# A change to a kernel

A Trainium2 kernel in raw Bass. Each change is traced through the code before it is run; then its result is given, and at the end why.

## The inputs

From the reference program:

~~~python
kernel_name = 'mk_dlrm_tower_d1_rec_r8_1a7abc'
~~~

The reference program's inputs, by name, type and shape:

~~~text
dense_ctx: float32 [512, 16]
ids: int32 [512, 39]
tbl_0: float32 [12500, 16]
tbl_1: float32 [12500, 16]
tbl_2: float32 [1250, 16]
tbl_3: float32 [1250, 16]
tbl_4: float32 [1000, 16]
tbl_5: float32 [1000, 16]
tbl_6: float32 [1250, 16]
tbl_7: float32 [125000, 16]
tbl_8: float32 [12500, 16]
tbl_9: float32 [1250, 16]
tbl_10: float32 [1250, 16]
tbl_11: float32 [1000, 16]
tbl_12: float32 [1250, 16]
tbl_13: float32 [1250, 16]
tbl_14: float32 [125000, 16]
tbl_15: float32 [1000, 16]
tbl_16: float32 [12500, 16]
tbl_17: float32 [1250, 16]
tbl_18: float32 [1250, 16]
tbl_19: float32 [125000, 16]
tbl_20: float32 [125000, 16]
tbl_21: float32 [1250, 16]
tbl_22: float32 [12500, 16]
tbl_23: float32 [12500, 16]
tbl_24: float32 [125000, 16]
tbl_25: float32 [12500, 16]
tbl_26: float32 [12500, 16]
tbl_27: float32 [12500, 16]
tbl_28: float32 [1250, 16]
tbl_29: float32 [125000, 16]
tbl_30: float32 [12500, 16]
tbl_31: float32 [125000, 16]
tbl_32: float32 [1000, 16]
tbl_33: float32 [1000, 16]
tbl_34: float32 [125000, 16]
tbl_35: float32 [1250, 16]
tbl_36: float32 [125000, 16]
tbl_37: float32 [125000, 16]
tbl_38: float32 [12500, 16]
W_top1: float32 [400, 512]
b_top1: float32 [512]
W_top2: float32 [512, 256]
b_top2: float32 [256]
W_top3: float32 [256, 1]
L0_rec_W0: float32 [128, 1521]
L0_rec_b0: float32 [128]
L0_rec_W1: float32 [128, 4992]
L0_rec_b1: float32 [128]
L0_rec_W2: float32 [128, 4992]
L0_rec_b2: float32 [128]
~~~

## The kernel

This version passes the check below.

~~~python
from contextlib import ExitStack
import numpy as np
import concourse.bass as bass
from concourse import mybir
F32 = mybir.dt.float32
F32R = mybir.dt.float32r
I32 = mybir.dt.int32
U32 = mybir.dt.uint32
ALU = mybir.AluOpType
ACT = mybir.ActivationFunctionType
AX = mybir.AxisListType
P = 128
B, F, D, H = 512, 39, 16, 128
FI, FO = 4, -(-F // 4)
FP = FI * FO
F1 = F + 1
CB = P // FI
COLS = CB * D
CHUNKS = B // CB
GB = P // D
GROUPS = CB // GB
R0 = F + 1
K0 = 3 * R0
T0 = (F // 2 + 1 + 2) // 3
COPIES = -(-(2 * R0 + F + 3 * T0) // F)
HID1, HID2, DENSE = 512, 256, 16
XT = 4
W1_PARTS = 3
C_FI, C_B, C_MASK = 0, FI, FI + CB
C_ID = C_MASK + GB
C_ALL = C_ID + P
JB = 4
OWNERS = "ADADAADADA"
BLOCKS = len(OWNERS)
HALF = BLOCKS // 2
NA, ND = OWNERS.count("A"), OWNERS.count("D")
NA0, ND0 = OWNERS[:HALF].count("A"), OWNERS[:HALF].count("D")
YA, YD = 3, 2
assert NA % YA == 0 and ND % YD == 0 and JB * BLOCKS >= F > JB * (BLOCKS - 1)
S_BIAS = JB * HALF
S_HALF = S_BIAS + 1
S_SUM = S_HALF + F - JB * HALF
SLOTS = S_SUM + 1
L0_TILES, L0_PRODS = 4, 2
L0_AFTER = ((0, 3), (0, 8), (1, 3), (1, 8), (2, 3), (2, 8), (3, 1))
LAY_AFTER, X0T_AFTER, G_AFTER = (0, 5), (1, 5), 6
DIAG_AFTER = {0: 0, 2: 1, 4: 2, 6: 3}
def fields_of(q):
    return range(JB * q, min(JB * q + JB, F))
def slot_of(q):
    return JB * q if q < HALF else S_HALF + JB * (q - HALF)
def uses_before(i, ring, x):
    if i >= ring:
        return T0 * x + i - ring + 1
    return 0 if isinstance(x, int) and x == 0 else T0 * (x - 1) + range(i, T0, ring)[-1] + 1
def wait_done(engine, semaphore, count):
    if not (isinstance(count, int) and count <= 0):
        engine.wait_ge(semaphore, count)
def build(nc, a):
    ctx = ExitStack()
    with ctx:
        def sb(name, shape, dt=F32):
            return ctx.enter_context(nc.sbuf_tensor(name, shape, dt))
        def ps(name, shape=(P, 512), dt=F32):
            return ctx.enter_context(nc.psum_tensor(name, list(shape), dt))
        def sem(name):
            return ctx.enter_context(nc.semaphore(name))
        const = sb("const", [P, C_ALL])
        rows = sb("rows", [P, CHUNKS, FO], I32)
        first_row = sb("first_row", [P, FO], I32)
        emb = sb("emb", [P, 2, FO * D])
        wide = sb("wide", [P, D, FP])
        x0 = sb("x0", [FP, COLS])
        x0t = sb("x0t", [P, XT, GROUPS * F1])
        w0 = sb("w0", [K0, T0, H])
        w1h = sb("w1h", [P, F * H], F32R)
        w1l = sb("w1l", [P, F * H], F32R)
        w2 = sb("w2", [P, F, H])
        x0a = sb("x0a", [K0, COLS])
        tiles = sb("tiles", [K0, L0_TILES, COLS])
        prod0 = sb("prod0", [K0, L0_PRODS, COLS])
        x1 = sb("x1", [P, COLS])
        x1h = sb("x1h", [P, COLS], F32R)
        x1l = sb("x1l", [P, COLS], F32R)
        prods = sb("prods", [P, SLOTS, H])
        x2t = sb("x2t", [P, GROUPS, H])
        diag = sb("diag", [P, 2, GB, F1])
        gram = sb("gram", [P, F1, B])
        z = sb("z", [P, 2, B])
        wt3 = sb("wt3", [P, HID2 // P])
        bias = sb("bias", [P, 2])
        bias2d = sb("bias2d", [P, 1])
        bt1 = sb("bt1", [P, HID1 // P])
        bt2 = sb("bt2", [P, HID2 // P])
        y = sb("y", [1, B])
        w0ab = gram[0:K0, 0:4, :].rearrange("p j b -> p (j b)")[:, 0:2 * T0 * H].rearrange("p (i n) -> p i n", i=2)
        after = prods[:, :, :].rearrange("p s h -> p (s h)")
        wt1 = after[:, 0:3 * HID1].rearrange("p (i n) -> p i n", i=3)
        wt2 = after[:, 3 * HID1:3 * HID1 + HID1 // P * HID2].rearrange("p (i n) -> p i n", i=HID1 // P)
        at = 3 * HID1 + HID1 // P * HID2
        wt1d, dense = after[0:DENSE, at:at + HID1], after[0:DENSE, at + HID1:at + HID1 + B]
        h1, h2 = gram[:, 0:4, :], gram[:, 4:6, :]
        scratch = nc.dram_tensor("x0_rows", (CHUNKS, COPIES * F, COLS), F32, kind="Internal").ap()
        acc0, misc, gps = ps("acc0"), ps("misc"), ps("gps")
        ya = [ps(f"ya{i}") for i in range(YA)]
        yd = [ps(f"yd{i}") for i in range(YD)]
        ids_in, const_in, w0_in, w1_in, w2_in = (sem(n) for n in ("ids_in", "const_in", "w0_in", "w1_in", "w2_in"))
        bias_in, mlp_in, out_done = sem("bias_in"), sem("mlp_in"), sem("out_done")
        gathered = [sem(f"gathered{i}") for i in range(2)]
        tile_in = [sem(f"tile_in{i}") for i in range(L0_TILES)]
        bias2d_ready = sem("bias2d_ready")
        w0_ready = sem("w0_ready")
        w1h_ready, w1_split = sem("w1h_ready"), sem("w1_split")
        rows_ready = sem("rows_ready")
        ones_ready = sem("ones_ready")
        wide_ready = sem("wide_ready")
        lay_done, x0_ready = sem("lay_done"), sem("x0_ready")
        scratch_in = sem("scratch_in")
        x0a_in = sem("x0a_in")
        prod0_ready, l0_done = sem("prod0_ready"), sem("l0_done")
        x1_ready = sem("x1_ready")
        x1h_front, x1h_back = sem("x1h_front"), sem("x1h_back")
        x1_front, x1_back = sem("x1_front"), sem("x1_back")
        z_sums = sem("z_sums")
        ya_ready, yd_ready = sem("ya_ready"), sem("yd_ready")
        ya_used, yd_used = sem("ya_used"), sem("yd_used")
        sums_done = sem("sums_done")
        x0t_done, x0t_ready = sem("x0t_done"), sem("x0t_ready")
        diag_ready = sem("diag_ready")
        g_done, g_ready = sem("g_done"), sem("g_ready")
        tail_mm, tail_act = sem("tail_mm"), sem("tail_act")
        FRONT, BACK = slice(0, (GROUPS - 1) * P), slice((GROUPS - 1) * P, COLS)
        def chunk_rows(c):
            return scratch[bass.ds(c, 1), :, :].rearrange("c r n -> (c r) n")
        def turned(c):
            return x0t[:, bass.ds(c & (XT - 1), 1), :].rearrange("p c n -> p (c n)")
        def w1_part(i):
            return slice(i * F // W1_PARTS * H, (i + 1) * F // W1_PARTS * H)
        hid, hid2 = (acc0, misc, gps, yd[1]), ya[0:2]
        block = ctx.enter_context(nc.Block())
        @block.sync
        def _(sp):
            def load_layer0(x):
                ready, free = 16 * (x + 1), T0 * x
                if not isinstance(x, int):
                    free = sp.to_reg(free)
                sp.wait_ge(scratch_in, ready)
                wait_done(sp, prod0_ready, free)
                for u in range(3):
                    sp.dma_start(x0a[u * R0:(u + 1) * R0, :], chunk_rows(x)[0:R0, :]).then_inc(x0a_in, 16)
                for i in range(T0):
                    wait_done(sp, prod0_ready, uses_before(i, L0_TILES, x))
                    sp.dma_start(tiles[:, i % L0_TILES, :],
                                 chunk_rows(x)[3 * i:3 * i + K0, :]).then_inc(tile_in[i % L0_TILES], 16)
            sp.dma_start(rows[:, :, :], a["ids"]).then_inc(ids_in, 16)
            sp.dma_start(first_row[:, :], a["first_row"]).then_inc(ids_in, 16)
            sp.dma_start(const[:, :], a["const"]).then_inc(const_in, 16)
            sp.dma_start(w0ab, a["w0ab"]).then_inc(w0_in, 16)
            for i, name in enumerate(("b0", "b2")):
                sp.dma_start(bias[:, i:i + 1], a[name].rearrange("(p o) -> p o", o=1)).then_inc(bias_in, 16)
            sp.dma_start(prods[:, S_BIAS, :], a["b1"].rearrange("(o h) -> o h", o=1).to_broadcast([P, H])
                         ).then_inc(bias_in, 16)
            sp.dma_start(w2[:, :, :], a["w1"]).then_inc(w1_in, 16)
            load_layer0(0)
            load_layer0(1)
            sp.wait_ge(w1_split, W1_PARTS)
            sp.dma_start(w2[:, :, :], a["w2"]).then_inc(w2_in, 16)
            with sp.Fori(2, CHUNKS) as x:
                load_layer0(x)
            sp.dma_start(wt3[:, :], a["w_top3"]).then_inc(mlp_in, 16)
            sp.dma_start(bt1[:, :], a["b_top1"]).then_inc(mlp_in, 16)
            sp.dma_start(bt2[:, :], a["b_top2"]).then_inc(mlp_in, 16)
            sp.wait_ge(sums_done, 2 * GROUPS * CHUNKS)
            sp.dma_start(wt1, a["W_top1"][0:3 * H, :].rearrange("(i p) n -> p i n", p=P)).then_inc(mlp_in, 16)
            sp.dma_start(wt1d, a["W_top1"][3 * H:, :]).then_inc(mlp_in, 16)
            sp.dma_start(dense, a["dense_t"]).then_inc(mlp_in, 16)
            sp.dma_start(wt2, a["W_top2"].rearrange("(i p) n -> p i n", p=P)).then_inc(mlp_in, 16)
            sp.wait_ge(tail_act, 8)
            sp.dma_start(a["out"].rearrange("b o -> o b"), y[:, :]).then_inc(out_done, 16)
            sp.wait_ge(out_done, 16)
        @block.gpsimd
        def _(pool):
            def gather(c, fo_range):
                for fo in fo_range:
                    pool.indirect_dma_start(
                        emb[:, c % 2, fo * D:(fo + 1) * D], None, a["tables"],
                        bass.IndirectOffsetOnAxis(ap=rows[:, c, fo:fo + 1].bitcast(U32), axis=0),
                    ).then_inc(gathered[c % 2], 16)
            def widen(c):
                pool.wait_ge(gathered[c % 2], 16 * FO * (c // 2 + 1))
                if c:
                    pool.wait_ge(lay_done, c)
                e = emb[:, c % 2, :].rearrange("p (f d o) -> p d f o", d=D, o=1).to_broadcast([P, D, FO, FI])
                mask = const[:, C_FI:C_FI + FI].rearrange("p (d f o) -> p d f o", d=1, f=1)
                pool.tensor_tensor(wide[:, :, :].rearrange("p d (f o) -> p d f o", o=FI), e,
                                   mask.to_broadcast([P, D, FO, FI]), ALU.mult).then_inc(wide_ready, 1)
            def multiply(x, i):
                if i == 0:
                    pool.wait_ge(x0a_in, 3 * 16 * (x + 1))
                slot = i % L0_TILES
                pool.wait_ge(tile_in[slot], 16 * (x * len(range(slot, T0, L0_TILES)) + i // L0_TILES + 1))
                wait_done(pool, l0_done, uses_before(i, L0_PRODS, x))
                pool.tensor_tensor(prod0[:, i % L0_PRODS, :], tiles[:, slot, :], x0a[:, :],
                                   ALU.mult).then_inc(prod0_ready, 1)
            def block_diagonal(c, g):
                n = GROUPS * c + g
                pool.wait_ge(x0t_ready, c + 1)
                wait_done(pool, g_done, n - 1)
                row = x0t[:, c % XT, g * F1:(g + 1) * F1].rearrange("p (o j) -> p o j", o=1)
                mask = const[:, C_MASK:C_MASK + GB].rearrange("p (b o) -> p b o", o=1)
                pool.tensor_tensor(diag[:, n % 2, :, :], row.to_broadcast([P, GB, F1]),
                                   mask.to_broadcast([P, GB, F1]), ALU.mult).then_inc(diag_ready, 1)
            pool.wait_ge(ids_in, 2 * 16)
            base = first_row[:, :].rearrange("p (o f) -> p o f", o=1).to_broadcast([P, CHUNKS, FO])
            pool.tensor_tensor(rows[:, :, :], rows[:, :, :], base, ALU.add).then_inc(rows_ready, 1)
            pool.wait_ge(rows_ready, 1)
            gather(0, range(FO))
            gather(1, range(FO))
            pool.memset(x0t[:, :, :].rearrange("p c (g j) -> p (c g) j", j=F1)[:, :, F:F1], 1.0).then_inc(ones_ready, 1)
            pool.wait_ge(const_in, 16)
            pool.wait_ge(ones_ready, 1)
            widen(0)
            widen(1)
            gather(2, range(FO))
            for i in range(T0):
                multiply(0, i)
            for c in range(CHUNKS):
                if c + 2 < CHUNKS:
                    widen(c + 2)
                for i in range(T0):
                    if c + 1 < CHUNKS:
                        multiply(c + 1, i)
                    if i in DIAG_AFTER:
                        block_diagonal(c, DIAG_AFTER[i])
                    if c + 3 < CHUNKS and 2 * i < FO:
                        gather(c + 3, range(2 * i, 2 * i + 2))
        @block.tensor
        def _(pe):
            def lay_out(c):
                pe.wait_ge(wide_ready, c + 1)
                for d in range(D):
                    mm = pe.matmul(misc[0:FP, d * CB:(d + 1) * CB], wide[:, d, :], const[:, C_B:C_B + CB],
                                   start=True, stop=True)
                mm.then_inc(lay_done, 1)
            def turn_x0(c):
                pe.wait_ge(x0_ready, c + 1)
                for g in range(GROUPS):
                    mm = pe.matmul(misc[:, g * F:(g + 1) * F], x0[0:F, g * P:(g + 1) * P],
                                   const[0:F, C_ID:C_ID + F], start=True, stop=True)
                mm.then_inc(x0t_done, 1)
            def layer0(x, i):
                pe.wait_ge(prod0_ready, T0 * x + i + 1)
                if i == 0:
                    wait_done(pe, x1_ready, x)
                pe.matmul(acc0[:, :], w0[:, i, :], prod0[:, i % L0_PRODS, :],
                          start=(i == 0), stop=(i == T0 - 1)).then_inc(l0_done, 1)
            def gram_group(n, g):
                pe.wait_ge(sums_done, 2 * n + 2)
                pe.wait_ge(diag_ready, n + 1)
                wait_done(pe, g_ready, n)
                pe.matmul(gps[:, 0:GB * F1], x2t[:, g, :],
                          diag[:, g % 2, :, :].rearrange("p b j -> p (b j)"),
                          start=True, stop=True).then_inc(g_done, 1)
            def layer1_block(n, g, q):
                k = OWNERS[:q].count(OWNERS[q])
                if OWNERS[q] == "A":
                    out, ready = ya[k % YA], ya_ready
                    wait_done(pe, ya_used, NA * n + k - YA + 1)
                else:
                    out, ready = yd[k % YD], yd_ready
                    wait_done(pe, yd_used, ND * n + k - YD + 1)
                fields = fields_of(q)
                cols = slice(fields[0] * H, (fields[-1] + 1) * H)
                xs, out = slice(g * P, (g + 1) * P), out[:, 0:len(fields) * H]
                pe.matmul(out, x1h[:, xs], w1h[:, cols], start=True, stop=False)
                pe.matmul(out, x1h[:, xs], w1l[:, cols], start=False, stop=False)
                pe.matmul(out, x1l[:, xs], w1h[:, cols], start=False, stop=True).then_inc(ready, 1)
            def chunk(c, prev, nxt, lay):
                for g in range(GROUPS):
                    if g == 0:
                        pe.wait_ge(x1_front, c + 1)
                    if g == GROUPS - 1:
                        pe.wait_ge(x1_back, c + 1)
                    for q in range(BLOCKS):
                        layer1_block(GROUPS * c + g, g, q)
                        if nxt and (g, q) in L0_AFTER:
                            layer0(c + 1, L0_AFTER.index((g, q)))
                        if lay and (g, q) == LAY_AFTER:
                            pe.wait_ge(x0t_ready, c + 2)
                            lay_out(c + 2)
                        if lay and (g, q) == X0T_AFTER:
                            turn_x0(c + 2)
                        if q == G_AFTER and (g or prev):
                            gram_group(GROUPS * c + g - 1, (g - 1) % GROUPS)
            pe.wait_ge(const_in, 16)
            lay_out(0)
            turn_x0(0)
            pe.wait_ge(x0t_ready, 1)
            lay_out(1)
            turn_x0(1)
            pe.wait_ge(w0_ready, 1)
            for i in range(T0):
                layer0(0, i)
            pe.wait_ge(w1_split, W1_PARTS)
            chunk(0, False, True, True)
            with pe.Fori(1, CHUNKS - 2) as c:
                chunk(c, True, True, True)
            chunk(CHUNKS - 2, True, True, False)
            chunk(CHUNKS - 1, True, False, False)
            gram_group(GROUPS * CHUNKS - 1, GROUPS - 1)
            l2 = yd[0]
            pe.wait_ge(w2_in, 16)
            pe.wait_ge(g_ready, GROUPS * CHUNKS)
            for j in range(F):
                mm = pe.matmul(l2[:, :], w2[:, j, :], gram[:, j, :], start=(j == 0), stop=(j == F - 1))
            mm.then_inc(tail_mm, 1)
            pe.wait_ge(mlp_in, 7 * 16)
            pe.wait_ge(z_sums, CHUNKS)
            for m, out in enumerate(hid):
                cols = slice(m * P, (m + 1) * P)
                pe.matmul(out[:, :], wt1[:, 0, cols], z[:, 0, :], start=True, stop=False)
                pe.matmul(out[:, :], wt1[:, 1, cols], gram[:, F, :], start=False, stop=False)
                pe.matmul(out[:, :], wt1d[:, cols], dense, start=False, stop=False)
            pe.wait_ge(tail_act, 1)
            for m, out in enumerate(hid):
                pe.matmul(out[:, :], wt1[:, 2, m * P:(m + 1) * P], z[:, 1, :],
                          start=False, stop=True).then_inc(tail_mm, 1)
            for i in range(HID1 // P):
                pe.wait_ge(tail_act, 2 + i)
                for m, out in enumerate(hid2):
                    mm = pe.matmul(out[:, :], wt2[:, i, m * P:(m + 1) * P], h1[:, i, :],
                                   start=(i == 0), stop=(i == HID1 // P - 1))
                    if i == HID1 // P - 1:
                        mm.then_inc(tail_mm, 1)
            for i in range(HID2 // P):
                pe.wait_ge(tail_act, 6 + i)
                mm = pe.matmul(l2[0:1, :], wt3[:, i:i + 1], h2[:, i, :],
                               start=(i == 0), stop=(i == HID2 // P - 1))
            mm.then_inc(tail_mm, 1)
        @block.vector
        def _(dve):
            def multiply(c, g, q):
                n, k, fields = GROUPS * c + g, OWNERS[:q].count("D"), fields_of(q)
                w, slot, at = len(fields), slot_of(q), g * F1 + fields[0]
                dve.wait_ge(yd_ready, ND * n + k + 1)
                if k in (0, ND0):
                    wait_done(dve, sums_done, 2 * n + (1 if k else 0) - 1)
                dve.tensor_tensor(prods[:, slot:slot + w, :],
                                  yd[k % YD][:, 0:w * H].rearrange("p (j h) -> p j h", h=H),
                                  turned(c)[:, at:at + w].rearrange("p (j o) -> p j o", o=1).to_broadcast([P, w, H]),
                                  ALU.mult).then_inc(yd_used, 1)
            def sum_half(c, g, half):
                n = GROUPS * c + g
                dve.wait_ge(ya_used, NA * n + (NA if half else NA0))
                dve.wait_ge(yd_used, ND * n + (ND if half else ND0))
                if half:
                    dve.wait_ge(sums_done, 2 * n + 1)
                    wait_done(dve, g_done, n - GROUPS + 1)
                    src, out = prods[:, S_HALF:SLOTS, :], x2t[:, g, :]
                else:
                    src, out = prods[:, 0:S_HALF, :], prods[:, S_SUM, :]
                dve.tensor_reduce(out, src.rearrange("p s h -> p h s"), AX.X, ALU.add).then_inc(sums_done, 1)
            def split_x1(c, cols, high, done):
                dve.wait_ge(high, c + 1)
                dve.tensor_tensor(x1l[:, cols], x1[:, cols], x1h[:, cols].bitcast(F32),
                                  ALU.subtract).then_inc(done, 1)
            def sum_dims(c):
                dve.tensor_reduce(z[:, 0, bass.ds(c * CB, CB)].rearrange("p (g b) -> p g b", g=GROUPS),
                                  x1[:, :].rearrange("p (g d b) -> p g b d", g=GROUPS, d=D), AX.X,
                                  ALU.add).then_inc(z_sums, 1)
            def chunk(c, prev, nxt):
                for g in range(GROUPS):
                    first = True
                    for half in range(2):
                        own = [q for q in range(half * HALF, (half + 1) * HALF) if OWNERS[q] == "D"]
                        for q in own:
                            multiply(c, g, q)
                            if q != own[0]:
                                continue
                            if half:
                                sum_half(c, g, 0)
                            elif g:
                                sum_half(c, g - 1, 1)
                            elif prev:
                                sum_half(c - 1, GROUPS - 1, 1)
                            if (g, half) == (0, 0):
                                split_x1(c, BACK, x1h_back, x1_back)
                            if (g, half) == (1, 0):
                                sum_dims(c)
                            if nxt and (g, half) == (GROUPS - 1, 1):
                                split_x1(c + 1, FRONT, x1h_front, x1_front)
            dve.wait_ge(w0_in, 16)
            dve.tensor_tensor(w0[:, :, :].rearrange("p s h -> p (s h)"), w0ab[:, 0], w0ab[:, 1],
                              ALU.add).then_inc(w0_ready, 1)
            w1 = w2[:, :, :].rearrange("p j h -> p (j h)")
            for i in range(W1_PARTS):
                dve.wait_ge(w1h_ready, i + 1)
                dve.tensor_tensor(w1l[:, w1_part(i)], w1[:, w1_part(i)], w1h[:, w1_part(i)].bitcast(F32),
                                  ALU.subtract).then_inc(w1_split, 1)
            dve.wait_ge(bias_in, 3 * 16)
            split_x1(0, FRONT, x1h_front, x1_front)
            chunk(0, False, True)
            with dve.Fori(1, CHUNKS - 1) as c:
                chunk(c, True, True)
            chunk(CHUNKS - 1, True, False)
            sum_half(CHUNKS - 1, GROUPS - 1, 1)
        @block.scalar
        def _(act):
            def evacuate_layout(c):
                act.wait_ge(lay_done, c + 1)
                wait_done(act, x0t_done, c)
                wait_done(act, scratch_in, 16 * c)
                act.activation(x0[:, :].rearrange("p (g d b) -> p g d b", g=GROUPS, d=D),
                               misc[0:FP, :].rearrange("p (d g b) -> p g d b", d=D, b=GB),
                               ACT.Copy).then_inc(x0_ready, 1)
                act.wait_ge(x0_ready, c + 1)
                act.dma_start(chunk_rows(c).rearrange("(u j) n -> j u n", u=COPIES),
                              x0[0:F, :].rearrange("p (u n) -> p u n", u=1).to_broadcast([F, COPIES, COLS]),
                              ).then_inc(scratch_in, 16)
            def evacuate_x0t(c):
                act.wait_ge(x0t_done, c + 1)
                act.activation(turned(c).rearrange("p (g j) -> p g j", j=F1)[:, :, 0:F],
                               misc[:, 0:GROUPS * F].rearrange("p (g j) -> p g j", j=F),
                               ACT.Copy).then_inc(x0t_ready, 1)
            def evacuate_x1(c):
                act.wait_ge(l0_done, T0 * (c + 1))
                wait_done(act, z_sums, c)
                act.activation(x1[:, :], acc0[:, :], ACT.Identity, bias=bias[:, 0:1]).then_inc(x1_ready, 1)
                act.wait_ge(x1_ready, c + 1)
                act.activation(x1h[:, FRONT], x1[:, FRONT], ACT.Copy).then_inc(x1h_front, 1)
            def split_back(c):
                wait_done(act, ya_ready, NA * GROUPS * c)
                act.activation(x1h[:, BACK], x1[:, BACK], ACT.Copy).then_inc(x1h_back, 1)
            def evacuate_gram(n):
                act.wait_ge(g_done, n + 1)
                act.activation(gram[:, :, bass.ds(n * GB, GB)],
                               gps[:, 0:GB * F1].rearrange("p (b j) -> p j b", b=GB),
                               ACT.Copy).then_inc(g_ready, 1)
            def multiply(c, g, q):
                n, k = GROUPS * c + g, OWNERS[:q].count("A")
                act.wait_ge(ya_ready, NA * n + k + 1)
                if k in (0, NA0):
                    wait_done(act, sums_done, 2 * n + (1 if k else 0) - 1)
                for i, j in enumerate(fields_of(q)):
                    mm = act.activation(prods[:, slot_of(q) + i, :], ya[k % YA][:, i * H:(i + 1) * H], ACT.Copy,
                                        scale=turned(c)[:, g * F1 + j:g * F1 + j + 1])
                mm.then_inc(ya_used, 1)
            def chunk(c, prev, nxt, lay):
                split_back(c)
                for g in range(GROUPS):
                    for q in range(BLOCKS):
                        if OWNERS[q] == "A":
                            multiply(c, g, q)
                        if lay and (g, q) == (LAY_AFTER[0], LAY_AFTER[1] + 2):
                            evacuate_layout(c + 2)
                        if lay and (g, q) == (X0T_AFTER[0], X0T_AFTER[1] + 2):
                            evacuate_x0t(c + 2)
                        if q == G_AFTER + 1 and (g or prev):
                            evacuate_gram(GROUPS * c + g - 1)
                        if nxt and (g, q) == (L0_AFTER[-1][0], L0_AFTER[-1][1] + 1):
                            evacuate_x1(c + 1)
            act.wait_ge(bias_in, 3 * 16)
            act.mul(bias2d[:, :], bias[:, 1:2], float(D)).then_inc(bias2d_ready, 1)
            evacuate_layout(0)
            evacuate_x0t(0)
            evacuate_layout(1)
            evacuate_x0t(1)
            act.wait_ge(w1_in, 16)
            w1 = w2[:, :, :].rearrange("p j h -> p (j h)")
            for i in range(W1_PARTS):
                act.activation(w1h[:, w1_part(i)], w1[:, w1_part(i)], ACT.Copy).then_inc(w1h_ready, 1)
            evacuate_x1(0)
            chunk(0, False, True, True)
            with act.Fori(1, CHUNKS - 2) as c:
                chunk(c, True, True, True)
            chunk(CHUNKS - 2, True, True, False)
            chunk(CHUNKS - 1, True, False, False)
            evacuate_gram(GROUPS * CHUNKS - 1)
            act.wait_ge(tail_mm, 1)
            act.wait_ge(bias2d_ready, 1)
            act.activation(z[:, 1, :], yd[0][:, :], ACT.Identity, bias=bias2d[:, 0:1]).then_inc(tail_act, 1)
            act.wait_ge(mlp_in, 7 * 16)
            for m, src in enumerate(hid):
                act.wait_ge(tail_mm, 2 + m)
                act.activation(h1[:, m, :], src[:, :], ACT.Relu, bias=bt1[:, m:m + 1]).then_inc(tail_act, 1)
            for m, src in enumerate(hid2):
                act.wait_ge(tail_mm, 6 + m)
                act.activation(h2[:, m, :], src[:, :], ACT.Relu, bias=bt2[:, m:m + 1]).then_inc(tail_act, 1)
            act.wait_ge(tail_mm, 8)
            act.activation(y[:, :], yd[0][0:1, :], ACT.Copy).then_inc(tail_act, 1)
def constants():
    pack = np.zeros((P, C_ALL), np.float32)
    for row in range(P):
        pack[row, C_FI + row // CB] = 1.0
        pack[row, C_B + row % CB] = 1.0
        pack[row, C_MASK + row % GB] = 1.0
        pack[row, C_ID + row] = 1.0
    return pack
def layer0_layout(w):
    w = w.reshape(H, F, F)
    pair = np.zeros((K0, 2, T0, H), np.float32)
    i = np.arange(F)
    for tile in range(T0):
        for u in range(3):
            shift = 3 * tile + u
            if shift > F // 2:
                continue
            pair[R0 * u:R0 * u + F, 0, tile] = w[:, i, (i + shift) % F].T
            if shift:
                pair[R0 * u:R0 * u + F, 1, tile] = w[:, (i + shift) % F, i].T
    return pair.reshape(K0, 2, T0 * H)
def kernel(**inputs):
    import concourse.bacc as bacc
    from concourse.bass_utils import run_bass_kernel_spmd
    def host(name):
        return np.ascontiguousarray(np.asarray(inputs[name]))
    tables = [host(f"tbl_{f}") for f in range(F)]
    starts = np.cumsum([0] + [len(t) for t in tables])
    field = np.minimum(np.arange(FP), F - 1).reshape(FO, FI)
    arrays = {
        "tables": np.concatenate(tables),
        "ids": host("ids").reshape(CHUNKS, CB, F)[:, :, field].transpose(3, 1, 0, 2).reshape(P, CHUNKS, FO),
        "first_row": np.repeat(starts[field.T].astype(np.int32), CB, axis=0),
        "const": constants(),
        "w0ab": layer0_layout(host("L0_rec_W0")),
        "w1": host("L0_rec_W1").reshape(H, F, H).transpose(2, 1, 0),
        "w2": host("L0_rec_W2").reshape(H, F, H).transpose(2, 1, 0),
        "b0": host("L0_rec_b0"), "b1": host("L0_rec_b1"), "b2": host("L0_rec_b2"),
        "W_top1": host("W_top1"), "W_top2": host("W_top2"),
        "dense_t": host("dense_ctx").T,
        "w_top3": host("W_top3").reshape(HID2 // P, P).T,
        "b_top1": host("b_top1").reshape(HID1 // P, P).T,
        "b_top2": host("b_top2").reshape(HID2 // P, P).T,
    }
    nc = bacc.Bacc("TRN2", target_bir_lowering=False, num_devices=1)
    aps = {}
    for name in arrays:
        arrays[name] = np.ascontiguousarray(arrays[name])
        aps[name] = nc.dram_tensor(f"in_{name}", arrays[name].shape, mybir.dt.from_np(arrays[name].dtype),
                                   kind="ExternalInput").ap()
    aps["out"] = nc.dram_tensor("out_y", (B, 1), F32, kind="ExternalOutput").ap()
    build(nc, aps)
    r = run_bass_kernel_spmd(nc, [{f"in_{n}": v for n, v in arrays.items()}], core_ids=[0])
    return r.results[0]["out_y"]
~~~

## The check

Each version is built for the chip and then run in the instruction-level simulator with its race detector on. The run must end, and the outputs must be finite and agree with the reference within bounds. A version can fail by a data race, a semaphore race, a deadlock, NaN or inf, wrong values, a read of memory that it has not written, or a refusal by the build. The simulator fills memory that was never written with NaN and refuses most reads of bytes that still belong to an earlier tile.

## Change 1, to the kernel above

~~~diff
--- before.py
+++ after.py
@@ -43,6 +43,7 @@
 SLOTS = S_SUM + 1
 L0_TILES, L0_PRODS = 4, 2
 L0_AFTER = ((0, 3), (0, 8), (1, 3), (1, 8), (2, 3), (2, 8), (3, 1))
+L0_AFTER_0 = ((1, 3), (1, 6), (1, 9), (2, 2), (2, 5), (2, 8), (3, 1))
 LAY_AFTER, X0T_AFTER, G_AFTER = (0, 5), (1, 5), 6
 DIAG_AFTER = {0: 0, 2: 1, 4: 2, 6: 3}
 def fields_of(q):
@@ -136,6 +137,14 @@
             return x0t[:, bass.ds(c & (XT - 1), 1), :].rearrange("p c n -> p (c n)")
         def w1_part(i):
             return slice(i * F // W1_PARTS * H, (i + 1) * F // W1_PARTS * H)
+        def multiply0(engine, x, i):
+            if i == 0:
+                engine.wait_ge(x0a_in, 3 * 16 * (x + 1))
+            slot = i % L0_TILES
+            engine.wait_ge(tile_in[slot], 16 * (x * len(range(slot, T0, L0_TILES)) + i // L0_TILES + 1))
+            wait_done(engine, l0_done, uses_before(i, L0_PRODS, x))
+            engine.tensor_tensor(prod0[:, i % L0_PRODS, :], tiles[:, slot, :], x0a[:, :],
+                                 ALU.mult).then_inc(prod0_ready, 1)
         hid, hid2 = (acc0, misc, gps, yd[1]), ya[0:2]
         block = ctx.enter_context(nc.Block())
         @block.sync
@@ -194,14 +203,6 @@
                 mask = const[:, C_FI:C_FI + FI].rearrange("p (d f o) -> p d f o", d=1, f=1)
                 pool.tensor_tensor(wide[:, :, :].rearrange("p d (f o) -> p d f o", o=FI), e,
                                    mask.to_broadcast([P, D, FO, FI]), ALU.mult).then_inc(wide_ready, 1)
-            def multiply(x, i):
-                if i == 0:
-                    pool.wait_ge(x0a_in, 3 * 16 * (x + 1))
-                slot = i % L0_TILES
-                pool.wait_ge(tile_in[slot], 16 * (x * len(range(slot, T0, L0_TILES)) + i // L0_TILES + 1))
-                wait_done(pool, l0_done, uses_before(i, L0_PRODS, x))
-                pool.tensor_tensor(prod0[:, i % L0_PRODS, :], tiles[:, slot, :], x0a[:, :],
-                                   ALU.mult).then_inc(prod0_ready, 1)
             def block_diagonal(c, g):
                 n = GROUPS * c + g
                 pool.wait_ge(x0t_ready, c + 1)
@@ -215,21 +216,21 @@
             pool.tensor_tensor(rows[:, :, :], rows[:, :, :], base, ALU.add).then_inc(rows_ready, 1)
             pool.wait_ge(rows_ready, 1)
             gather(0, range(FO))
-            gather(1, range(FO))
+            gather(1, range(3))
             pool.memset(x0t[:, :, :].rearrange("p c (g j) -> p (c g) j", j=F1)[:, :, F:F1], 1.0).then_inc(ones_ready, 1)
             pool.wait_ge(const_in, 16)
             pool.wait_ge(ones_ready, 1)
             widen(0)
+            gather(1, range(3, FO))
+            gather(2, range(2))
             widen(1)
-            gather(2, range(FO))
-            for i in range(T0):
-                multiply(0, i)
+            gather(2, range(2, FO))
             for c in range(CHUNKS):
                 if c + 2 < CHUNKS:
                     widen(c + 2)
                 for i in range(T0):
                     if c + 1 < CHUNKS:
-                        multiply(c + 1, i)
+                        multiply0(pool, c + 1, i)
                     if i in DIAG_AFTER:
                         block_diagonal(c, DIAG_AFTER[i])
                     if c + 3 < CHUNKS and 2 * i < FO:
@@ -276,6 +277,7 @@
                 pe.matmul(out, x1h[:, xs], w1l[:, cols], start=False, stop=False)
                 pe.matmul(out, x1l[:, xs], w1h[:, cols], start=False, stop=True).then_inc(ready, 1)
             def chunk(c, prev, nxt, lay):
+                l0_after = L0_AFTER if prev else L0_AFTER_0
                 for g in range(GROUPS):
                     if g == 0:
                         pe.wait_ge(x1_front, c + 1)
@@ -283,8 +285,8 @@
                         pe.wait_ge(x1_back, c + 1)
                     for q in range(BLOCKS):
                         layer1_block(GROUPS * c + g, g, q)
-                        if nxt and (g, q) in L0_AFTER:
-                            layer0(c + 1, L0_AFTER.index((g, q)))
+                        if nxt and (g, q) in l0_after:
+                            layer0(c + 1, l0_after.index((g, q)))
                         if lay and (g, q) == LAY_AFTER:
                             pe.wait_ge(x0t_ready, c + 2)
                             lay_out(c + 2)
@@ -295,12 +297,12 @@
             pe.wait_ge(const_in, 16)
             lay_out(0)
             turn_x0(0)
+            pe.wait_ge(w0_ready, 1)
+            for i in range(T0):
+                layer0(0, i)
             pe.wait_ge(x0t_ready, 1)
             lay_out(1)
             turn_x0(1)
-            pe.wait_ge(w0_ready, 1)
-            for i in range(T0):
-                layer0(0, i)
             pe.wait_ge(w1_split, W1_PARTS)
             chunk(0, False, True, True)
             with pe.Fori(1, CHUNKS - 2) as c:
@@ -377,21 +379,23 @@
                             multiply(c, g, q)
                             if q != own[0]:
                                 continue
+                            if nxt and (g, half) == (GROUPS - 1, 1):
+                                split_x1(c + 1, FRONT, x1h_front, x1_front)
+                            if (g, half) == (0, 0):
+                                split_x1(c, BACK, x1h_back, x1_back)
                             if half:
                                 sum_half(c, g, 0)
                             elif g:
                                 sum_half(c, g - 1, 1)
                             elif prev:
                                 sum_half(c - 1, GROUPS - 1, 1)
-                            if (g, half) == (0, 0):
-                                split_x1(c, BACK, x1h_back, x1_back)
                             if (g, half) == (1, 0):
                                 sum_dims(c)
-                            if nxt and (g, half) == (GROUPS - 1, 1):
-                                split_x1(c + 1, FRONT, x1h_front, x1_front)
             dve.wait_ge(w0_in, 16)
             dve.tensor_tensor(w0[:, :, :].rearrange("p s h -> p (s h)"), w0ab[:, 0], w0ab[:, 1],
                               ALU.add).then_inc(w0_ready, 1)
+            for i in range(T0):
+                multiply0(dve, 0, i)
             w1 = w2[:, :, :].rearrange("p j h -> p (j h)")
             for i in range(W1_PARTS):
                 dve.wait_ge(w1h_ready, i + 1)
@@ -457,19 +461,19 @@
                             evacuate_x0t(c + 2)
                         if q == G_AFTER + 1 and (g or prev):
                             evacuate_gram(GROUPS * c + g - 1)
-                        if nxt and (g, q) == (L0_AFTER[-1][0], L0_AFTER[-1][1] + 1):
+                        if nxt and (g, q) == (L0_AFTER[-1][0], L0_AFTER[-1][1] - 1):
                             evacuate_x1(c + 1)
             act.wait_ge(bias_in, 3 * 16)
             act.mul(bias2d[:, :], bias[:, 1:2], float(D)).then_inc(bias2d_ready, 1)
             evacuate_layout(0)
             evacuate_x0t(0)
-            evacuate_layout(1)
-            evacuate_x0t(1)
             act.wait_ge(w1_in, 16)
             w1 = w2[:, :, :].rearrange("p j h -> p (j h)")
             for i in range(W1_PARTS):
                 act.activation(w1h[:, w1_part(i)], w1[:, w1_part(i)], ACT.Copy).then_inc(w1h_ready, 1)
             evacuate_x1(0)
+            evacuate_layout(1)
+            evacuate_x0t(1)
             chunk(0, False, True, True)
             with act.Fori(1, CHUNKS - 2) as c:
                 chunk(c, True, True, True)
~~~

### Trace

1. The hunks, in order.
 - `L0_AFTER_0`: new PE schedule for chunk 0 (acc0, prod0, l0_done).
 - `multiply0(engine, x, i)`: the Pool multiply made engine-generic (x0a, tiles, prod0; x0a_in, tile_in, l0_done, prod0_ready).
 - Pool start: gather(1) is split 3 + 7, gather(2) is split 2 + 8, and parts of both move between widen(0) and widen(1) (emb slots 0 and 1, gathered[0] and gathered[1]). The x=0 multiplies leave Pool.
 - PE: `l0_after` chosen by `prev`; layer0(0, i) moves ahead of lay_out(1).
 - DVE: both split_x1 calls move ahead of sum_half; seven multiply0(dve, 0, i) are added.
 - ACT: evacuate_x1(c+1) moves from (3,2) to (3,0); layout(1) and x0t(1) move after evacuate_x1(0).

2. Constants: T0 = (19+1+2)//3 = 7, FO = 10, K0 = 120, CB = 32, CHUNKS = 16, GROUPS = 4. OWNERS gives D at q = 1, 3, 6, 8 and A at 0, 2, 4, 5, 7, 9, so NA = 6, ND = 4, NA0 = 3, ND0 = 2.

3. multiply0 on DVE. Operands are fp32 SBUF tensors on partitions 0..119, all starting at partition 0, legal for VectorE. DVE waits x0a_in 48 and tile_in[i%4] at 16 or 32. Do two engines incrementing prod0_ready confuse a wait? DVE makes 1..7. Pool's first increment needs x0a_in 96, which SP issues only after prod0_ready 7, and also l0_done 7. PE's waits for 1..7 are therefore met by DVE alone. prod0 slot 0 for x=1 needs l0_done 7 and slot 1 needs 6. Closed by `wait_done(engine, l0_done, uses_before(i, L0_PRODS, x))`.

4. Start-up deadlock? ACT does layout(0), x0t(0), three w1h copies, evacuate_x1(0) (l0_done 7), then layout(1). PE does lay_out(0), turn_x0(0), layer0(0, 0..6), then lay_out(1). DVE gives w0_ready, seven products, then w1_split. SP issues the w1 load before load_layer0(0). load_layer0(1) waits scratch_in 32, supplied by layout(1), which depends on none of SP's later work. No cycle. misc is rewritten by lay_out(1) only after x0t_ready 1. x0 is rewritten after scratch_in 16.

5. Chunk 0 schedule. Pool multiply0(1,2) needs l0_done 8, from PE (1,3). diag(0,0) precedes it, so gram_group(0) at (1,6) is served. diag(0,1) comes after multiply0(1,2), in time for (2,6). multiply0(1,6) needs l0_done 12, the entry at (2,5), and diag(0,2) needs g_done 1, from (1,6). SP's last tile of x=1 needs prod0_ready 10, after (1,3); PE's chunk 0 needs nothing from SP beyond that. layer0(1,6) at (3,1) is reachable. It closes.

6. ACT evacuate_x1(c+1) at (3,0) waits l0_done 7(c+2), from PE after block (3,1). Can PE reach it with ACT stalled? Block (3,0) needs ya_used 6n-2 and (3,1) needs yd_used 4n-1, both from group n-1. ACT has already finished group 2. Yes. x1h FRONT is columns 0..383, groups 0..2, whose matmuls precede that layer0 on PE; the Trainium skill states that matmuls complete in program order. x1 is guarded by z_sums c+1, and the BACK split by PE's x1_back wait at g = 3.

7. DVE split_x1(c+1, FRONT) now stands before sum_half(c,3,0). It needs ACT (3,0) and PE (3,1); PE's yd_used 4n-1 is group 2's third D multiply. ACT's wait at q=5 is sums_done 2n, made in DVE's (3,0) half. No cycle. split_x1(c, BACK) needs split_back(c), which waits ya_ready 24c; PE's last block of the preceding chunk is an A block, needing only ya_used of earlier blocks. x1l BACK is free by then.

8. x0t(1) later: its first readers are in chunk 1, and PE waits `x0t_ready, c + 2` = 2 in chunk 0 at (0,5). Closed by that wait.

9. Pool gathers. Order now: gather(0), gather(1, 0..2), memset, widen(0), gather(1, 3..9), gather(2, 0..1), widen(1), gather(2, 2..9). gather(c) writes `emb[:, c % 2, fo * D:(fo + 1) * D]`; gather(2) thus writes slot 0, columns 0..31. widen(0) reads all 160 columns of `emb[:, 0, :]`. What orders that read before the write?

10. In the starting kernel widen(1) stood between them, with `pool.wait_ge(lay_done, c)` at c=1. lay_done 1 follows PE's `wide_ready, 1` wait, which follows widen(0)'s completion, so gather(2) was ordered. Now the first two gather(2) DMAs are issued before that wait. Between widen(0) and them stand only seven gather(1) issues, with no wait on wide_ready or lay_done. The pair is a Pool read and a DMA write of the same bytes, related only by issue order.

11. Does Pool's queue order close it? The Trainium skill's GPSIMD page says consecutive Pool instructions are not a barrier between the Q7 cores: completion gates what waits on the semaphore, not the next Pool instruction. Descriptors come from a pair of Q7 cores, and no wait shows that the other cores have finished reading their partitions of emb when the gather's data lands. The kernel itself waits `rows_ready` between a Pool add and the gather that uses it. DVE also waits on its own sums_done before rewriting prods. So the suspicion stays open.

12. The later gathers: gather(2, 2..9) follows widen(1)'s lay_done 1 and is ordered. gather(3) in the c=0 trip writes slot 1 after widen(2)'s lay_done 2, which implies widen(1) finished. At a middle trip, c=7, gather(10) writes slot 0 after widen(9)'s lay_done 9, hence after widen(8). The last gather, at c=12, writes slot 1 after widen(14)'s lay_done 14. Only gather(2, 0..1) is loose. On gathered[0], widen(0)'s wait for 160 passes before gather(2) is issued, and widen(2) waits 320, so the counts are sound.

13. Weighing: the DVE multiplies, the chunk 0 schedule and the moved evacuations all close. What remains is gather(2, range(2)) overwriting emb slot 0 columns 0..31 with no semaphore path from widen(0)'s read. Its timing makes corruption unlikely, since seven DMA issues stand between, but a detector that needs an ordering edge should report it early. The doubt is whether same-queue issue is credited as order for a write after a read. The forecast is a data race on emb.

Verdict before the run: it fails with a data race (chance of passing: 32 in 100).

### Result

The version failed with a data race.

~~~text
RaceCondition: Single-core race (core 0)
WRITE(emb) without proper synchronization with prior op READ(emb) which is Pool instruction #21, but this WRITE is only synchronized with Pool instructions through #20. The current op is SDMA packets on SWDGE queue 0 (qPoolDynamic) engines 0,1,2,3,4,5,6,7,8,9,10,11,12,13,14,15 (#20 on engine 0).
Prior Instruction I-232 :  PL TensorTensor wait:S[gathered0]>=160 out=[dt.float32@wide_set:[[640, 128], [1, 640]]] in=[dt.float32@emb_set:[[320, 128], [1, 16], [16, 10], [0, 4]], dt.float32@const_set:[[172, 128], [0, 16], [0, 10], [1, 4]]] op=AluOpType.mult  update:S[wide_ready]++1
Current Instruction I-256 :  PL DMACopy out=[dt.float32@emb_set:[[320, 128], [1, 16]]] in=[dt.float32@in_tables_set:[[16, 1408500], [1, 16]], dt.uint32@rows_set+20:[[160, 128], [1, 1]], R[Pool_last_index_254]] queue=qPoolDynamic mode=Copy oob_is_err=True cce_op=AluOpType.bypass single_packet=False ant_dge_precooked=False  update:S[gathered0]+=16
~~~

## Trying a fix

Step 10 found this. READ(emb), Pool #21, is widen(0), which waits gathered0 >= 160; the WRITE at rows+20 is gather(2)'s first DMA, ordered only through Pool #20. The repair must supply widen(0)'s completion before `gather(2, range(2))`; a wait there leaves gather(1) early.

~~~diff
--- before.py
+++ after.py
@@ -223,4 +223,5 @@
             widen(0)
             gather(1, range(3, FO))
+            pool.wait_ge(wide_ready, 1)
             gather(2, range(2))
             widen(1)
~~~

Only widen(0) can raise wide_ready to 1, since widen(1) comes later on Pool, so the wait orders both early gather(2) DMAs after the read. It needs nothing from another engine beyond what widen(0) already needed, so it adds no cycle. Counts on gathered[0] stay at 160 and 320. The remaining risk is a fault in the moved DVE or ACT work that this early stop hid; a recount of those waits finds none. Chance of passing: 90 in 100.

The patched version passed the check.

The run confirms that the added wait supplies the missing order and that no other checked fault remains; the patched version was not run on a chip. The patch cures the fault. It gives up the overlap of the first two gather(2) issues with `widen(0)`, but keeps them ahead of `widen(1)`'s `lay_done` wait. Moving them behind `widen(1)` would also order them, at the cost of that part of the change.

## Why change 1 failed

Completion of a Pool instruction releases what waits on its semaphore; it does not hold back the next Pool instruction. The rule comes from the Trainium skill's GPSIMD page; the message says that this WRITE is only synchronized with Pool instructions through #20. Change 1 issues `gather(2, range(2))` after `widen(0)` with no wait on its completion. Before change 1, `pool.wait_ge(lay_done, c)` in `widen(1)` stood between that read of emb slot 0 and the gathers, and `lay_done` 1 comes only after `widen(0)` has completed. Whether the seven gathers always outlast the read on a chip was not run.

The trace in hindsight. Steps 9 to 11 decided it: emb slot 0, columns 0..31, written before the first `lay_done` wait, with queue order refused as an edge. Recounted and holding are l0_done 7 and 6 for x = 1, 8 and 12 in chunk 0, prod0_ready 10, ya_used 6n-2, yd_used 4n-1, and `lay_done` 9 and 14 for the later gathers. The result settles the doubt in step 13, whether the check takes issue on one Pool queue as order for a write after a read: for a gather's write after a Pool compute instruction's read it does not. The patched version keeps the other moves of change 1, which bears out steps 3 to 8 in the simulator only.

To carry over. When a DMA is moved ahead of a wait on the engine that issues it, check whether that wait was the only path from an earlier read of the buffer to the DMA that overwrites it. To the race detector, issue order on that engine is not such a path from a compute instruction's read, even where the read ran on the same engine.
